# A change to a kernel

A Trainium2 kernel in raw Bass. Each change is traced through the code before it is run; then its result is given, and at the end why.

## The kernel

This version passes the check below.

~~~python
from contextlib import ExitStack
import concourse.bass as bass
from concourse import mybir
ALU = mybir.AluOpType
ACT = mybir.ActivationFunctionType
AX = mybir.AxisListType
F32 = mybir.dt.float32
BF16 = mybir.dt.bfloat16
P = 128
LN_EPS = 1e-5
MULT_FLOOR = 1e-7
PREFIX_FLOOR = 1e-7
LN_PREFIX_FLOOR = -16.11809565095832
RGLRU_C = 8.0
def sandwich_kernel(nc, x, a_param, ig_w, ig_b, ag_w, ag_b, gate_w, expert_bias,
                    w_up, w_down, shared_up, shared_down, out):
    B, T, D = x.shape
    H, BW, _ = ig_w.shape
    E, HID, _ = w_up.shape
    TOK = B * T
    NT = TOK // P
    GT = 4
    GW = GT * P
    NG = TOK // GW
    GPB = NG // B
    HT = E * HID // P
    SH = HID // 2
    NUP = HT + 2
    assert D == P and E * HID % P == 0 and NG == B * GPB and T == GPB * GW
    DOWN = []
    for j in range(HT):
        for e in range(E):
            lo, hi = max(0, e * HID - j * P), min(P, (e + 1) * HID - j * P)
            if lo < hi:
                DOWN.append((j, e, lo, hi))
    NBLK = len(DOWN)
    CHUNKS = [(HT, NUP), (0, 4), (4, 8), (8, HT)]
    POOL_SQ = (1, 3, 5, 9, HT, HT + 1)
    NPOOL = len(POOL_SQ)
    NPOOL_E = sum(k < HT for k in POOL_SQ)
    NROUTER = 17
    def ups_of(g, i):
        e = g + (i > 0)
        return [(e, k) for k in range(*CHUNKS[i])] if 0 <= e < NG else []
    x_dram = x.rearrange("b (c p) d -> p (b c) d", p=P)
    out_dram = out.rearrange("b (c p) d -> p (b c) d", p=P)
    with ExitStack() as ctx:
        def sb(name, shape, dt=F32):
            return ctx.enter_context(nc.sbuf_tensor(name, shape, dt))
        def ps(name, shape, dt=F32):
            return ctx.enter_context(nc.psum_tensor(name, shape, dt))
        def sem(name):
            return ctx.enter_context(nc.semaphore(name))
        psT = ps("psT", [P, GT, P])
        psF = ps("psF", [P, 512])
        psU = ps("psU", [P, 2, 512])
        psZ = ps("psZ", [P, 2, E, P])
        ident = sb("ident", [P, P])
        identb = sb("identb", [P, P], BF16)
        wgx = sb("wgx", [P, P])
        wga = sb("wga", [P, P])
        gate_nat = sb("gate_nat", [E, P])
        gateT = sb("gateT", [P, E])
        ebias = sb("ebias", [P, E])
        rank = sb("rank", [P, E])
        gw_nat = sb("gw_nat", [P, 2, BW])
        head = sb("head", [P, H])
        cols = sb("cols", [P, 16])
        wup_nat = sb("wup_nat", [P, HT, P])
        wdn_nat = sb("wdn_nat", [P, E * HID])
        sup_nat = sb("sup_nat", [SH, 2, P])
        sdn_nat = sb("sdn_nat", [P, HID])
        wupT = sb("wupT", [P, HT, P], BF16)
        wdT = sb("wdT", [P, NBLK, P], BF16)
        supT = sb("supT", [P, 2, SH])
        sdnT = sb("sdnT", [SH, 2, P])
        x_tok = sb("x_tok", [P, NT, P])
        xn_tok = sb("xn_tok", [P, 2, GT, P])
        xT = sb("xT", [P, NG, GW])
        gx = sb("gx", [P, NG, GW])
        la = sb("la", [P, B, T])
        mu = sb("mu", [P, NG, GW])
        Ls = sb("Ls", [P, B, T])
        qs = sb("qs", [P, B, T])
        hT = sb("hT", [P, 2, GW])
        x3T = sb("x3T", [P, 2, GW])
        x3b = sb("x3b", [P, 2, GW], BF16)
        gb = sb("gb", [P, 2, HT, GW], BF16)
        hs = sb("hs", [SH, 2, 2, GW])
        zs = sb("zs", [P, 2, E, P], BF16)
        fs = sb("fs", [P, 2, GT, P])
        ob = sb("ob", [P, 2, GT, P])
        st = sb("st", [P, NT, 6])
        mv = sb("mv", [P, 4, NT, 2])
        lnv = sb("lnv", [P, 4, NT])
        rstd = sb("rstd", [P, 4, NT])
        nmr = sb("nmr", [P, 4, NT])
        kk = sb("kk", [P, NT])
        er = sb("er", [P, GT, E])
        rt = sb("rt", [P, 12, GT, E])
        rm = sb("rm", [P, 4, GT])
        w2 = sb("w2", [P, NT, E])
        laf = la[:, :, :].rearrange("p b (g n) -> p (b g) n", n=GW)
        zeroc, epsc, onec, igb, agb, apar, sp4, sp8 = (cols[:, i:i + 1] for i in range(8))
        spt = cols[:, 8:13]
        s_x = [sem(f"s_xload{g}") for g in range(NG)]
        s_wg0 = sem("s_wg0")
        s_gates = sem("s_gates")
        s_wrt = sem("s_wrt")
        s_wup = sem("s_wup")
        s_wdn = sem("s_wdn")
        s_wsh = sem("s_wsh")
        s_id0 = sem("s_id0")
        s_id = sem("s_id")
        s_idb = sem("s_idb")
        s_const = sem("s_const")
        s_rank = sem("s_rank")
        s_sp = sem("s_sp")
        s_spd = sem("s_spd")
        s_wt = sem("s_wt")
        s_we = sem("s_we")
        s_wm = sem("s_wm")
        s_dv = sem("s_dv")
        s_rv = sem("s_rv")
        s_ln = sem("s_ln")
        s_st = [sem(f"s_st{k}") for k in range(4)]
        s_r = [sem(f"s_r{k}") for k in range(4)]
        s_nm = [sem(f"s_nm{k}") for k in range(4)]
        s_xn = sem("s_xn")
        s_xn3 = sem("s_xn3")
        s_xp = sem("s_xp")
        s_xT = sem("s_xT")
        s_z = sem("s_z")
        s_t = sem("s_t")
        s_ta = sem("s_ta")
        s_a2 = sem("s_a2")
        s_la = sem("s_la")
        s_u = sem("s_u")
        s_ym = sem("s_ym")
        s_m = sem("s_m")
        s_n = sem("s_n")
        s_L = sem("s_L")
        s_lq = sem("s_lq")
        s_q = sem("s_q")
        s_h = sem("s_h")
        s_hp = sem("s_hp")
        s_x2 = sem("s_x2")
        s_x3p = sem("s_x3p")
        s_x3 = sem("s_x3")
        s_x3b = sem("s_x3b")
        s_rt = sem("s_rlog")
        s_er = sem("s_er")
        s_w = sem("s_w")
        s_up = sem("s_up")
        s_relu = sem("s_relu")
        s_sqd = sem("s_sqd")
        s_sqp = sem("s_sqp")
        s_down = sem("s_down")
        s_zs = sem("s_zs")
        s_f = sem("s_f")
        s_fe = sem("s_fe")
        s_y = sem("s_y")
        s_kk = sem("s_kk")
        s_wgb = sem("s_wgb")
        s_o2 = sem("s_o2")
        s_out = [sem(f"s_out{k}") for k in range(2)]
        block = ctx.enter_context(nc.Block())
        def tiles(g):
            return slice(g * GT, (g + 1) * GT)
        PREP = [("up", 0, 4), ("up", 4, 8), ("up", 8, HT), ("down", 0, 4), ("down", 4, 8),
                ("down", 8, HT), ("small", 0, 5)]
        @block.sync
        def _(sp):
            for g in range(NG):
                sp.dma_start(x_tok[:, tiles(g), :], x_dram[:, tiles(g), :]).then_inc(s_x[g], 16)
            for g in range(NG):
                sp.wait_ge(s_o2, g + 1)
                sp.dma_start(out_dram[:, tiles(g), :], ob[:, g % 2, :, :]).then_inc(s_out[g % 2], 16)
            for k in range(2):
                sp.wait_ge(s_out[k], 16 * NG // 2)
        @block.gpsimd
        def _(pool):
            nc.gpsimd.memset(head[:, :], 1.0).then_inc(s_wg0, 1)
            nc.gpsimd.memset(ident[:, :], 0.0).then_inc(s_id0, 1)
            pool.wait_ge(s_id0, 1)
            nc.gpsimd.affine_select(out=ident[:, :], in_=ident[:, :], compare_op=ALU.not_equal, fill=1.0, base=0,
                                    pattern=[[-1, P]], channel_multiplier=1).then_inc(s_id, 1)
            pool.wait_ge(s_wg0, 1)
            nc.gpsimd.affine_select(out=head[:, :], in_=head[:, :], compare_op=ALU.is_ge, fill=0.0, base=0,
                                    pattern=[[-BW, H]], channel_multiplier=1).then_inc(s_wg0, 1)
            pool.wait_ge(s_wg0, 2)
            nc.gpsimd.affine_select(out=head[:, :], in_=head[:, :], compare_op=ALU.is_ge, fill=0.0, base=BW - 1,
                                    pattern=[[BW, H]], channel_multiplier=-1).then_inc(s_wg0, 1)
            for e in range(E):
                nc.gpsimd.memset(rank[:, e:e + 1], float(E - e)).then_inc(s_rank, 1)
            def normalise(k, g, done):
                pool.wait_ge(s_nm[k], g + 1)
                for i in range(GT):
                    t = g * GT + i
                    last = nc.gpsimd.tensor_scalar(xn_tok[:, g % 2, i, :], x_tok[:, t, :], rstd[:, k, t:t + 1],
                                                   nmr[:, k, t:t + 1], ALU.mult, ALU.add)
                last.then_inc(done, 1)
            for g in range(NG):
                if g >= 2:
                    pool.wait_ge(s_xp, g - 1)
                normalise(0, g, s_xn)
            pool.wait_ge(s_we, len(PREP))
            for n, (j, e, lo, hi) in enumerate(DOWN):
                if lo > 0:
                    nc.gpsimd.affine_select(out=wdT[:, n, :], in_=wdT[:, n, :], compare_op=ALU.is_ge, fill=0.0,
                                            base=-lo, pattern=[[0, P]], channel_multiplier=1).then_inc(s_wm, 1)
                if hi < P:
                    nc.gpsimd.affine_select(out=wdT[:, n, :], in_=wdT[:, n, :], compare_op=ALU.is_ge, fill=0.0,
                                            base=hi - 1, pattern=[[0, P]], channel_multiplier=-1).then_inc(s_wm, 1)
            def gate_input(g):
                pool.wait_ge(s_u, g + 1)
                pool.wait_ge(s_m, g + 1)
                nc.gpsimd.tensor_tensor(gx[:, g, :], gx[:, g, :], mu[:, g, :], ALU.mult).then_inc(s_n, 1)
            for g in range(GPB):
                gate_input(g)
            for g in range(-2, NG + 1):
                for i in range(GT):
                    c, d = g + 2, g - 1
                    if i == 0 and GPB <= g + 2 + GPB - 0 < NG:
                        gate_input(g + 2 + GPB)
                    if i == 3 and c < NG:
                        if c >= 2:
                            pool.wait_ge(s_x3p, c - 1)
                        normalise(2, c, s_xn3)
                    for e, k in ups_of(g, i):
                        if k in POOL_SQ:
                            pool.wait_ge(s_relu, NUP * e + k + 1)
                            v = gb[:, e % 2, k, :] if k < HT else hs[:, e % 2, k - HT, :]
                            nc.gpsimd.tensor_tensor(v, v, v, ALU.mult).then_inc(s_sqp, 1)
                    if i == 3 and d >= 0:
                        pool.wait_ge(s_y, d + 1)
                        if d >= 2:
                            pool.wait_ge(s_out[d % 2], 16 * (d // 2))
                        nc.gpsimd.tensor_tensor(ob[:, d % 2, :, :], fs[:, d % 2, :, :], x_tok[:, tiles(d), :],
                                                ALU.add).then_inc(s_o2, 1)
        @block.scalar
        def _(act):
            act.dma_start(gw_nat[:, 0, :], ig_w.rearrange("h i j -> (h i) j")).then_inc(s_gates, 16)
            act.dma_start(gw_nat[:, 1, :], ag_w.rearrange("h i j -> (h i) j")).then_inc(s_gates, 16)
            act.dma_start(apar, a_param.rearrange("(d o) -> d o", o=1)).then_inc(s_gates, 16)
            act.dma_start(igb, ig_b.rearrange("h (j o) -> (h j) o", o=1)).then_inc(s_gates, 16)
            act.dma_start(agb, ag_b.rearrange("h (j o) -> (h j) o", o=1)).then_inc(s_gates, 16)
            nc.scalar.preload_act_table_set("natural_log_exp_and_others")
            act.dma_start(wup_nat[:, :, :], w_up.rearrange("e h d -> (e h) d").rearrange("(j p) d -> p j d", p=P)
                          ).then_inc(s_wup, 16)
            act.dma_start(wdn_nat[:, :].rearrange("d (e h) -> d e h", e=E), w_down.rearrange("e d h -> d e h")
                          ).then_inc(s_wdn, 16)
            act.dma_start(sup_nat[:, :, :], shared_up.rearrange("(c p) d -> p c d", p=SH)).then_inc(s_wsh, 16)
            act.dma_start(sdn_nat[:, :], shared_down).then_inc(s_wsh, 16)
            act.dma_start(gate_nat[:, :], gate_w).then_inc(s_wrt, 16)
            act.dma_start(ebias[:, :], expert_bias.rearrange("(o e) -> o e", o=1).broadcast_to([P, E])
                          ).then_inc(s_wrt, 16)
            lncount = [0]
            def inv_std(k, g):
                act.wait_ge(s_st[k], g + 1)
                nc.scalar.activation(lnv[:, k, tiles(g)], mv[:, k, tiles(g), 1], ACT.Ln, bias=epsc).then_inc(s_ln, 1)
                lncount[0] += 1
                act.wait_ge(s_ln, lncount[0])
                nc.scalar.activation(rstd[:, k, tiles(g)], lnv[:, k, tiles(g)], ACT.Exp,
                                     scale=-0.5).then_inc(s_r[k], 1)
            def copy_xT(g):
                act.wait_ge(s_xp, g + 1)
                nc.scalar.copy(xT[:, g, :], psU[:, g % 2, :]).then_inc(s_xT, 1)
            act.wait_ge(s_const, 1)
            inv_std(0, 0)
            inv_std(0, 1)
            act.wait_ge(s_gates, 16 * 5)
            nc.scalar.activation(spt[:, 0:1], apar, ACT.Abs).then_inc(s_sp, 1)
            act.wait_ge(s_sp, 1)
            nc.scalar.activation(spt[:, 1:2], spt[:, 0:1], ACT.Exp, scale=-1.0).then_inc(s_sp, 1)
            act.wait_ge(s_sp, 2)
            nc.scalar.activation(spt[:, 3:4], spt[:, 1:2], ACT.Ln, bias=onec).then_inc(s_sp, 1)
            for g in range(2, NG):
                inv_std(0, g)
                if g >= NG - 4:
                    copy_xT(g - (NG - 4))
            act.wait_ge(s_spd, 5)
            nc.scalar.preload_act_table_set("exp_and_others")
            for g in range(NG):
                if g + 4 < NG:
                    copy_xT(g + 4)
                act.wait_ge(s_z, g + 1)
                zx = psZ[:, g % 2, 0:4, :].rearrange("p e d -> p (e d)")
                za = psZ[:, g % 2, 4:8, :].rearrange("p e d -> p (e d)")
                nc.scalar.activation(laf[:, g, :], za, ACT.Tanh, bias=agb, scale=0.5).then_inc(s_ta, 1)
                nc.scalar.activation(gx[:, g, :], zx, ACT.Tanh, bias=igb, scale=0.5).then_inc(s_t, 1)
                act.wait_ge(s_ta, g + 1)
                nc.scalar.activation(mu[:, g, :], laf[:, g, :], ACT.Exp, bias=sp8, scale=sp8).then_inc(s_a2, 1)
            for g in range(NG):
                act.wait_ge(s_ym, g + 1)
                nc.scalar.activation(mu[:, g, :], mu[:, g, :], ACT.Sqrt, scale=-0.25).then_inc(s_m, 1)
            nc.scalar.preload_act_table_set("natural_log_exp_and_others")
            def ratio(b):
                act.wait_ge(s_lq, b + 1)
                nc.scalar.activation(qs[:, b, 1:T], qs[:, b, 1:T], ACT.Exp).then_inc(s_q, 1)
            def relu(g, k):
                n = NUP * g + k
                act.wait_ge(s_up, n + 1)
                if g >= 2 and k == 0:
                    act.wait_ge(s_down, GT * (g - 1))
                if g >= 2 and k == HT:
                    act.wait_ge(s_f, GT * (g - 1))
                if k < HT:
                    nc.scalar.activation(gb[:, g % 2, k, :], psU[:, n % 2, :], ACT.Relu).then_inc(s_relu, 1)
                else:
                    nc.scalar.activation(hs[:, g % 2, k - HT, :], psU[0:SH, n % 2, :], ACT.Relu).then_inc(s_relu, 1)
            ratio(0)
            for g in range(-2, NG + 1):
                for i in range(GT):
                    t = GT * g + i
                    c, d = g + 2, g - 1
                    if i == 0 and 0 <= c - 1 < NG:
                        act.wait_ge(s_x3p, c)
                        if c - 1 >= 2:
                            act.wait_ge(s_up, NUP * (c - 2))
                        flat = psT[:, :, :].rearrange("p t d -> p (t d)")
                        nc.scalar.copy(x3T[:, (c - 1) % 2, :], flat).then_inc(s_x3, 1)
                        nc.scalar.copy(x3b[:, (c - 1) % 2, :], flat).then_inc(s_x3b, 1)
                    if i == 3 and c < NG:
                        inv_std(2, c)
                    for e, k in ups_of(g, i):
                        relu(e, k)
                    if 1 <= t <= NT:
                        u = t - 1
                        act.wait_ge(s_f, u + 1)
                        if u >= 2 * GT and u % GT == 0:
                            act.wait_ge(s_o2, u // GT - 1)
                        nc.scalar.copy(fs[:, (u // GT) % 2, u % GT, :], psF[:, 0:P]).then_inc(s_fe, 1)
                    if i == 0 and 0 <= c - 1 < NG:
                        act.wait_ge(s_rt, c)
                        if c - 1 >= 1:
                            act.wait_ge(s_w, c - 1)
                        nc.scalar.activation(er[:, :, :], psT[:, :, 0:E], ACT.Exp, scale=-1.0).then_inc(s_er, 1)
                    if i == 0 and c % 2 == 1 and (c + 1) // 2 < B:
                        ratio((c + 1) // 2)
                    if i == 1 and c < NG:
                        inv_std(1, c)
                    if i == 1 and d >= 0:
                        inv_std(3, d)
                    if i == 2 and d >= 0:
                        act.wait_ge(s_kk, d + 1)
                        for ii in range(GT):
                            u = d * GT + ii
                            v = fs[:, d % 2, ii, :]
                            last = nc.scalar.activation(v, v, ACT.Identity, bias=kk[:, u:u + 1],
                                                        scale=rstd[:, 3, u:u + 1])
                        last.then_inc(s_y, 1)
        @block.tensor
        def _(pe):
            def prepare(n):
                kind, lo, hi = PREP[n]
                if n >= 2:
                    pe.wait_ge(s_we, n - 1)
                dst = psT if n % 2 == 0 else psF[:, :].rearrange("p (t d) -> p t d", d=P)
                if kind == "up":
                    pe.wait_ge(s_wup, 16)
                    for j in range(lo, hi):
                        last = nc.tensor.transpose(dst[:, j - lo, :], wup_nat[:, j, :], ident[:, :])
                elif kind == "down":
                    pe.wait_ge(s_wdn, 16)
                    for j in range(lo, hi):
                        last = nc.tensor.transpose(dst[:, j - lo, :], wdn_nat[:, j * P:(j + 1) * P], ident[:, :])
                else:
                    pe.wait_ge(s_wsh, 32)
                    pe.wait_ge(s_wrt, 32)
                    for c in range(2):
                        nc.tensor.transpose(dst[:, c, 0:SH], sup_nat[:, c, :], ident[0:SH, 0:SH])
                        nc.tensor.transpose(dst[0:SH, 2 + c, :], sdn_nat[:, c * SH:(c + 1) * SH], ident[:, :])
                    last = nc.tensor.transpose(dst[:, 0, SH:SH + E], gate_nat[:, :], ident[0:E, 0:E])
                last.then_inc(s_wt, 1)
            def gates(g):
                pe.wait_ge(s_xT, g + 1)
                if g >= 2:
                    pe.wait_ge(s_t, g - 1)
                nc.tensor.matmul(psZ[:, g % 2, 0:4, :].rearrange("p e d -> p (e d)"), wgx[:, :], xT[:, g, :],
                                 start=True, stop=True)
                nc.tensor.matmul(psZ[:, g % 2, 4:8, :].rearrange("p e d -> p (e d)"), wga[:, :], xT[:, g, :],
                                 start=True, stop=True).then_inc(s_z, 1)
            def transpose_x(g):
                pe.wait_ge(s_xn, g + 1)
                if g >= 2:
                    pe.wait_ge(s_xT, g - 1)
                for i in range(GT):
                    last = nc.tensor.transpose(psU[:, g % 2, i * P:(i + 1) * P], xn_tok[:, g % 2, i, :], ident[:, :])
                last.then_inc(s_xp, 1)
            pe.wait_ge(s_id, 1)
            transpose_x(0)
            transpose_x(1)
            pe.wait_ge(s_wgb, 2)
            for g in range(NG):
                if g + 2 < NG:
                    transpose_x(g + 2)
                if g < len(PREP):
                    prepare(g)
                gates(g)
            def up(g, k):
                n = NUP * g + k
                if k == 0:
                    pe.wait_ge(s_x3b, g + 1)
                if n >= 2:
                    pe.wait_ge(s_relu, n - 1)
                else:
                    pe.wait_ge(s_xT, NG)
                if k < HT:
                    nc.tensor.matmul(psU[:, n % 2, :], wupT[:, k, :], x3b[:, g % 2, :],
                                     start=True, stop=True).then_inc(s_up, 1)
                else:
                    nc.tensor.matmul(psU[0:SH, n % 2, :], supT[:, k - HT, :], x3T[:, g % 2, :],
                                     start=True, stop=True).then_inc(s_up, 1)
            def down(t):
                g, i = divmod(t, GT)
                if i == 0:
                    pe.wait_ge(s_sqd, (HT - NPOOL_E) * (g + 1))
                    pe.wait_ge(s_sqp, NPOOL * g + NPOOL_E)
                if t >= 2:
                    pe.wait_ge(s_zs, t - 1)
                else:
                    pe.wait_ge(s_t, NG)
                if t == 0:
                    pe.wait_ge(s_wm, n_masked)
                m = 0
                started = set()
                while m < NBLK:
                    j, e, _, _ = DOWN[m]
                    both = m + 1 < NBLK and DOWN[m + 1][0] == j and DOWN[m + 1][1] // 4 == e // 4
                    c = 2 if both else 1
                    last = nc.tensor.matmul(psZ[:, t % 2, e:e + c, :].rearrange("p e d -> p (e d)"),
                                            gb[:, g % 2, j, i * P:(i + 1) * P],
                                            wdT[:, m:m + c, :].rearrange("p e d -> p (e d)"),
                                            start=e // 4 not in started, stop=m + c == NBLK, skip_group_check=True)
                    started.add(e // 4)
                    m += c
                last.then_inc(s_down, 1)
            def total(t):
                g, i = divmod(t, GT)
                if i == 0:
                    pe.wait_ge(s_sqp, NPOOL * (g + 1))
                pe.wait_ge(s_zs, t + 1)
                if t >= 1:
                    pe.wait_ge(s_fe, t)
                for e in range(E):
                    nc.tensor.matmul(psF[:, 0:P], identb[:, :], zs[:, t % 2, e, :], start=e == 0, stop=False)
                for c in range(2):
                    last = nc.tensor.matmul(psF[:, 0:P], hs[:, g % 2, c, i * P:(i + 1) * P], sdnT[:, c, :],
                                            start=False, stop=c == 1)
                last.then_inc(s_f, 1)
            n_masked = sum((lo > 0) + (hi < P) for _, _, lo, hi in DOWN)
            pe.wait_ge(s_idb, 1)
            pe.wait_ge(s_we, len(PREP))
            for g in range(-2, NG + 1):
                for i in range(GT):
                    t = GT * g + i
                    c = g + 2
                    ups = ups_of(g, i)
                    for e, k in ups[:2]:
                        up(e, k)
                    if 0 <= t < NT:
                        down(t)
                    for e, k in ups[2:]:
                        up(e, k)
                    if 1 <= t <= NT:
                        total(t - 1)
                    if i == 0 and 0 <= c - 1 < NG:
                        pe.wait_ge(s_x3b, c)
                        for ii in range(GT):
                            last = nc.tensor.matmul(psT[:, ii, 0:E], x3T[:, (c - 1) % 2, ii * P:(ii + 1) * P],
                                                    gateT[:, :], start=True, stop=True)
                        last.then_inc(s_rt, 1)
                    if i == 0 and c < NG:
                        pe.wait_ge(s_h, c + 1)
                        if c >= 1:
                            pe.wait_ge(s_er, c)
                        for ii in range(GT):
                            last = nc.tensor.transpose(psT[:, ii, :], hT[:, c % 2, ii * P:(ii + 1) * P], ident[:, :])
                        last.then_inc(s_hp, 1)
                    if i == 3 and c < NG:
                        pe.wait_ge(s_xn3, c + 1)
                        pe.wait_ge(s_x2, c + 1)
                        for ii in range(GT):
                            last = nc.tensor.transpose(psT[:, ii, :], xn_tok[:, c % 2, ii, :], ident[:, :])
                        last.then_inc(s_x3p, 1)
        @block.vector
        def _(dve):
            stc = [0]
            def bn(k, g, src):
                for i in range(GT):
                    last = nc.vector.bn_stats(st[:, g * GT + i, :], src(i))
                last.then_inc(s_dv, 1)
                stc[0] += 1
            def aggregate(k, g):
                dve.wait_ge(s_dv, stc[0])
                for i in range(GT):
                    last = nc.vector.bn_aggr(mv[:, k, g * GT + i, :], st[:, g * GT + i, :])
                last.then_inc(s_st[k], 1)
            def statistics(k, g, src):
                bn(k, g, src)
                aggregate(k, g)
            def neg_mean(k, g):
                dve.wait_ge(s_r[k], g + 1)
                return nc.vector.scalar_tensor_tensor(out=nmr[:, k, tiles(g)], in0=mv[:, k, tiles(g), 0], scalar=-1.0,
                                                      in1=rstd[:, k, tiles(g)], op0=ALU.mult, op1=ALU.mult
                                                      ).then_inc(s_nm[k], 1)
            nc.vector.memset(zeroc, 0.0)
            nc.vector.memset(onec, 1.0)
            nc.vector.memset(epsc, LN_EPS).then_inc(s_const, 1)
            nc.vector.memset(qs[:, :, 0:1], 0.0)
            nc.vector.memset(Ls[:, :, 0:1], -LN_PREFIX_FLOOR)
            dve.wait_ge(s_id, 1)
            nc.vector.tensor_copy(identb[:, :], ident[:, :]).then_inc(s_idb, 1)
            def gate_constants():
                dve.wait_ge(s_gates, 16 * 5)
                dve.wait_ge(s_wg0, 3)
                for n, w in enumerate((wgx, wga)):
                    nc.vector.tensor_tensor(w[:, :].rearrange("p (h j) -> p h j", h=H),
                                            gw_nat[:, n, :].unsqueeze(1).broadcast_to([P, H, BW]),
                                            head[:, :].unsqueeze(2).broadcast_to([P, H, BW]), ALU.mult
                                            ).then_inc(s_wgb, 1)
                nc.vector.tensor_scalar(igb, igb, 0.5, None, ALU.mult).then_inc(s_spd, 1)
                nc.vector.tensor_scalar(agb, agb, 0.5, None, ALU.mult).then_inc(s_spd, 1)
                dve.wait_ge(s_sp, 3)
                nc.vector.scalar_tensor_tensor(out=spt[:, 4:5], in0=apar, scalar=0.0, in1=spt[:, 3:4],
                                               op0=ALU.max, op1=ALU.add).then_inc(s_spd, 1)
                dve.wait_ge(s_spd, 3)
                nc.vector.tensor_scalar(sp4, spt[:, 4:5], -RGLRU_C / 2, None, ALU.mult).then_inc(s_spd, 1)
                nc.vector.tensor_scalar(sp8, spt[:, 4:5], -RGLRU_C, None, ALU.mult).then_inc(s_spd, 1)
            for g in range(NG):
                dve.wait_ge(s_x[g], 16)
                statistics(0, g, lambda i: x_tok[:, g * GT + i, :])
                if g >= 1:
                    neg_mean(0, g - 1)
                if g == 3:
                    gate_constants()
            neg_mean(0, NG - 1)
            def evacuate(n):
                kind, lo, hi = PREP[n]
                dve.wait_ge(s_wt, n + 1)
                src = psT if n % 2 == 0 else psF[:, :].rearrange("p (t d) -> p t d", d=P)
                if kind == "up":
                    nc.vector.tensor_copy(wupT[:, lo:hi, :], src[:, 0:hi - lo, :]).then_inc(s_we, 1)
                elif kind == "down":
                    for m, (j, e, _, _) in enumerate(DOWN):
                        if lo <= j < hi:
                            last = nc.vector.tensor_copy(wdT[:, m, :], src[:, j - lo, :])
                    last.then_inc(s_we, 1)
                else:
                    nc.vector.tensor_copy(supT[:, :, :], src[:, 0:2, 0:SH])
                    nc.vector.tensor_copy(sdnT[:, :, :], src[0:SH, 2:4, :])
                    nc.vector.tensor_copy(gateT[:, :], src[:, 0, SH:SH + E]).then_inc(s_we, 1)
            def prefix(b):
                dve.wait_ge(s_la, GPB * (b + 1))
                nc.vector.tensor_tensor_scan(Ls[:, b, 1:T], la[:, b, 0:T - 1], zeroc.broadcast_to([P, T - 1]),
                                             -LN_PREFIX_FLOOR, ALU.add, ALU.max).then_inc(s_L, 1)
                dve.wait_ge(s_L, b + 1)
                nc.vector.scalar_tensor_tensor(out=qs[:, b, 1:T], in0=Ls[:, b, 0:T - 1], scalar=-1.0,
                                               in1=la[:, b, 0:T - 1], op0=ALU.mult, op1=ALU.max).then_inc(s_lq, 1)
            dve.wait_ge(s_spd, 5)
            for g in range(NG):
                dve.wait_ge(s_t, g + 1)
                nc.vector.scalar_tensor_tensor(out=gx[:, g, :], in0=gx[:, g, :], scalar=1.0, in1=xT[:, g, :],
                                               op0=ALU.add, op1=ALU.mult).then_inc(s_u, 1)
                if g < len(PREP):
                    evacuate(g)
                dve.wait_ge(s_a2, g + 1)
                nc.vector.tensor_scalar(mu[:, g, :], mu[:, g, :], 1.0, -MULT_FLOOR, ALU.subtract,
                                        ALU.min).then_inc(s_ym, 1)
                nc.vector.tensor_scalar(laf[:, g, :], laf[:, g, :], sp4, sp4, ALU.mult, ALU.add).then_inc(s_la, 1)
                if g == GPB:
                    prefix(0)
            def scan(c):
                b, half = divmod(c, GPB)
                dve.wait_ge(s_q, b + 1)
                dve.wait_ge(s_n, c + 1)
                if half:
                    dve.wait_ge(s_h, c)
                if c >= 2:
                    dve.wait_ge(s_hp, c - 1)
                nc.vector.tensor_tensor_scan(hT[:, c % 2, :], qs[:, b, half * GW:(half + 1) * GW], gx[:, c, :],
                                             hT[:, (c - 1) % 2, GW - 1:GW] if half else 0.0,
                                             ALU.mult, ALU.add).then_inc(s_h, 1)
            def square(e, k):
                dve.wait_ge(s_relu, NUP * e + k + 1)
                v = gb[:, e % 2, k, :]
                nc.vector.tensor_tensor(v, v, v, ALU.mult).then_inc(s_sqd, 1)
            def router(g, n):
                def R(n):
                    return rt[:, n, :, :]
                def over_e(v):
                    return v.unsqueeze(2).broadcast_to([P, GT, E])
                def over_t(v):
                    return v.unsqueeze(1).broadcast_to([P, GT, E])
                tt = nc.vector.tensor_tensor
                if n == 0:
                    dve.wait_ge(s_er, g + 1)
                    ins = nc.vector.tensor_scalar(R(0), er[:, :, :], 1.0, None, ALU.add)
                else:
                    dve.wait_ge(s_rv, (NROUTER - 1) * g + n)
                if n == 1:
                    ins = nc.vector.reciprocal(R(1), R(0))
                if n == 2:
                    ins = tt(R(2), R(1), over_t(ebias[:, :]), ALU.add)
                pick, m = divmod(n - 3, 6)
                src, key, hot = 2 + 4 * pick, 3 + 4 * pick, 5 + 4 * pick
                if 3 <= n <= 13:
                    if m == 0:
                        ins = nc.vector.tensor_reduce(rm[:, 2 * pick, :], R(src), AX.X, ALU.max)
                    if m == 1:
                        ins = tt(R(key), R(src), over_e(rm[:, 2 * pick, :]), ALU.is_equal)
                    if m == 2:
                        ins = tt(R(key + 1), R(key), over_t(rank[:, :]), ALU.mult)
                    if m == 3:
                        ins = nc.vector.tensor_reduce(rm[:, 2 * pick + 1, :], R(key + 1), AX.X, ALU.max)
                    if m == 4:
                        ins = tt(R(hot), R(key + 1), over_e(rm[:, 2 * pick + 1, :]), ALU.is_equal)
                    if m == 5:
                        ins = nc.vector.scalar_tensor_tensor(out=R(6), in0=R(5), scalar=-3e38, in1=R(2),
                                                             op0=ALU.mult, op1=ALU.add)
                if n == 14:
                    ins = tt(R(10), R(5), R(9), ALU.add)
                if n == 15:
                    ins = tt(R(11), R(10), R(1), ALU.mult)
                if n == 16:
                    ins = tt(w2[:, tiles(g), :], R(11), R(11), ALU.mult)
                    ins.then_inc(s_w, 1)
                else:
                    ins.then_inc(s_rv, 1)
            dve.wait_ge(s_rank, E)
            dve.wait_ge(s_wrt, 32)
            prefix(1)
            for g in range(-2, NG + 1):
                for i in range(GT):
                    t = GT * g + i
                    c, d = g + 2, g - 1
                    if 0 <= t < NT:
                        dve.wait_ge(s_down, t + 1)
                        if i == 0:
                            dve.wait_ge(s_w, g + 1)
                        if t >= 2:
                            dve.wait_ge(s_f, t - 1)
                        nc.vector.tensor_tensor(zs[:, t % 2, :, :], psZ[:, t % 2, :, :],
                                                w2[:, t, :].unsqueeze(2).broadcast_to([P, E, P]),
                                                ALU.mult).then_inc(s_zs, 1)
                    steps = iter(range(6 * (i - 1), min(6 * i, NROUTER)) if i and 0 <= g + 1 < NG else ())
                    def route():
                        for n in steps:
                            router(g + 1, n)
                            break
                    if i == 0 and c < NG:
                        scan(c)
                    if i == 0 and g in (-2, -1):
                        prefix(g + 4)
                    if i == 1 and c < NG:
                        dve.wait_ge(s_hp, c + 1)
                        bn(1, c, lambda ii: psT[:, ii, :])
                        route()
                        aggregate(1, c)
                    route()
                    if 2 <= t <= NT + 1:
                        u = t - 2
                        dve.wait_ge(s_fe, u + 1)
                        ins = nc.vector.bn_stats(st[:, u, :], fs[:, (u // GT) % 2, u % GT, :])
                        if u % GT == GT - 1:
                            ins.then_inc(s_dv, 1)
                            stc[0] += 1
                            route()
                            aggregate(3, d)
                    if i == 2 and d >= 0:
                        neg_mean(3, d)
                        route()
                        dve.wait_ge(s_nm[3], d + 1)
                        nc.vector.tensor_tensor(kk[:, tiles(d)], nmr[:, 1, tiles(d)], nmr[:, 3, tiles(d)],
                                                ALU.add).then_inc(s_kk, 1)
                    if i == 2 and c < NG:
                        neg_mean(1, c)
                        for ii in range(GT):
                            u = c * GT + ii
                            last = nc.vector.scalar_tensor_tensor(out=x_tok[:, u, :], in0=psT[:, ii, :],
                                                                  scalar=rstd[:, 1, u:u + 1], in1=x_tok[:, u, :],
                                                                  op0=ALU.mult, op1=ALU.add)
                        last.then_inc(s_x2, 1)
                        route()
                        dve.wait_ge(s_x2, c + 1)
                        bn(2, c, lambda ii: x_tok[:, c * GT + ii, :])
                        route()
                        aggregate(2, c)
                    if i == 3 and c < NG:
                        neg_mean(2, c)
                    route()
                    for e, k in ups_of(g, i):
                        if k not in POOL_SQ:
                            square(e, k)
                            route()
                    for n in steps:
                        router(g + 1, n)
_INS = ['L0_attn_x', 'L0_attn_a_param', 'L0_attn_ig_w', 'L0_attn_ig_b', 'L0_attn_ag_w', 'L0_attn_ag_b',
        'L0_ffn_gate_w', 'L0_ffn_expert_bias', 'L0_ffn_w_up', 'L0_ffn_w_down', 'L0_ffn_shared_w_up',
        'L0_ffn_shared_w_down']
def kernel(**inputs):
    import numpy as _np
    import concourse.bacc as _bacc
    from concourse import mybir as _mybir
    from concourse.bass_utils import run_bass_kernel_spmd as _run
    nc = _bacc.Bacc("TRN2", target_bir_lowering=False, num_devices=1)
    arrays, args = {}, []
    for name in _INS:
        a = _np.ascontiguousarray(inputs[name])
        arrays[f"in_{name}_dram"] = a
        args.append(nc.dram_tensor(f"in_{name}_dram", a.shape, _mybir.dt.from_np(a.dtype), kind="ExternalInput").ap())
    shape = inputs['L0_attn_x'].shape
    args.append(nc.dram_tensor("out_0_dram", shape, _mybir.dt.float32, kind="ExternalOutput").ap())
    sandwich_kernel(nc, *args)
    r = _run(nc, [arrays], core_ids=[0])
    return r.results[0]["out_0_dram"]
~~~

## The check

Each version is built for the chip and then run in the instruction-level simulator with its race detector on. The run must end, and the outputs must be finite and agree with the reference within bounds. A version can fail by a data race, a semaphore race, a deadlock, NaN or inf, wrong values, a read of memory that it has not written, or a refusal by the build. The simulator fills memory that was never written with NaN and refuses most reads of bytes that still belong to an earlier tile.

## Change 1, to the kernel above

~~~diff
--- before.py
+++ after.py
@@ -55,6 +55,7 @@
         psF = ps("psF", [P, 512])
         psU = ps("psU", [P, 2, 512])
         psZ = ps("psZ", [P, 2, E, P])
+        logits = psF[:, P:2 * P].rearrange("p (t e) -> p t e", t=GT)[:, :, 0:E]
         ident = sb("ident", [P, P])
         identb = sb("identb", [P, P], BF16)
         wgx = sb("wgx", [P, P])
@@ -126,6 +127,7 @@
         s_st = [sem(f"s_st{k}") for k in range(4)]
         s_r = [sem(f"s_r{k}") for k in range(4)]
         s_nm = [sem(f"s_nm{k}") for k in range(4)]
+        s_xn0 = sem("s_xn0")
         s_xn = sem("s_xn")
         s_xn3 = sem("s_xn3")
         s_xp = sem("s_xp")
@@ -173,6 +175,15 @@
         def _(sp):
             for g in range(NG):
                 sp.dma_start(x_tok[:, tiles(g), :], x_dram[:, tiles(g), :]).then_inc(s_x[g], 16)
+            sp.dma_start(wup_nat[:, :, :], w_up.rearrange("e h d -> (e h) d").rearrange("(j p) d -> p j d", p=P)
+                         ).then_inc(s_wup, 16)
+            sp.dma_start(wdn_nat[:, :].rearrange("d (e h) -> d e h", e=E), w_down.rearrange("e d h -> d e h")
+                         ).then_inc(s_wdn, 16)
+            sp.dma_start(sup_nat[:, :, :], shared_up.rearrange("(c p) d -> p c d", p=SH)).then_inc(s_wsh, 16)
+            sp.dma_start(sdn_nat[:, :], shared_down).then_inc(s_wsh, 16)
+            sp.dma_start(gate_nat[:, :], gate_w).then_inc(s_wrt, 16)
+            sp.dma_start(ebias[:, :], expert_bias.rearrange("(o e) -> o e", o=1).broadcast_to([P, E])
+                         ).then_inc(s_wrt, 16)
             for g in range(NG):
                 sp.wait_ge(s_o2, g + 1)
                 sp.dma_start(out_dram[:, tiles(g), :], ob[:, g % 2, :, :]).then_inc(s_out[g % 2], 16)
@@ -200,7 +211,7 @@
                     last = nc.gpsimd.tensor_scalar(xn_tok[:, g % 2, i, :], x_tok[:, t, :], rstd[:, k, t:t + 1],
                                                    nmr[:, k, t:t + 1], ALU.mult, ALU.add)
                 last.then_inc(done, 1)
-            for g in range(NG):
+            for g in range(1, NG):
                 if g >= 2:
                     pool.wait_ge(s_xp, g - 1)
                 normalise(0, g, s_xn)
@@ -221,12 +232,8 @@
             for g in range(-2, NG + 1):
                 for i in range(GT):
                     c, d = g + 2, g - 1
-                    if i == 0 and GPB <= g + 2 + GPB - 0 < NG:
+                    if i == 0 and g + 2 + GPB < NG:
                         gate_input(g + 2 + GPB)
-                    if i == 3 and c < NG:
-                        if c >= 2:
-                            pool.wait_ge(s_x3p, c - 1)
-                        normalise(2, c, s_xn3)
                     for e, k in ups_of(g, i):
                         if k in POOL_SQ:
                             pool.wait_ge(s_relu, NUP * e + k + 1)
@@ -240,21 +247,12 @@
                                                 ALU.add).then_inc(s_o2, 1)
         @block.scalar
         def _(act):
+            nc.scalar.preload_act_table_set("natural_log_exp_and_others")
             act.dma_start(gw_nat[:, 0, :], ig_w.rearrange("h i j -> (h i) j")).then_inc(s_gates, 16)
             act.dma_start(gw_nat[:, 1, :], ag_w.rearrange("h i j -> (h i) j")).then_inc(s_gates, 16)
             act.dma_start(apar, a_param.rearrange("(d o) -> d o", o=1)).then_inc(s_gates, 16)
             act.dma_start(igb, ig_b.rearrange("h (j o) -> (h j) o", o=1)).then_inc(s_gates, 16)
             act.dma_start(agb, ag_b.rearrange("h (j o) -> (h j) o", o=1)).then_inc(s_gates, 16)
-            nc.scalar.preload_act_table_set("natural_log_exp_and_others")
-            act.dma_start(wup_nat[:, :, :], w_up.rearrange("e h d -> (e h) d").rearrange("(j p) d -> p j d", p=P)
-                          ).then_inc(s_wup, 16)
-            act.dma_start(wdn_nat[:, :].rearrange("d (e h) -> d e h", e=E), w_down.rearrange("e d h -> d e h")
-                          ).then_inc(s_wdn, 16)
-            act.dma_start(sup_nat[:, :, :], shared_up.rearrange("(c p) d -> p c d", p=SH)).then_inc(s_wsh, 16)
-            act.dma_start(sdn_nat[:, :], shared_down).then_inc(s_wsh, 16)
-            act.dma_start(gate_nat[:, :], gate_w).then_inc(s_wrt, 16)
-            act.dma_start(ebias[:, :], expert_bias.rearrange("(o e) -> o e", o=1).broadcast_to([P, E])
-                          ).then_inc(s_wrt, 16)
             lncount = [0]
             def inv_std(k, g):
                 act.wait_ge(s_st[k], g + 1)
@@ -277,13 +275,12 @@
             nc.scalar.activation(spt[:, 3:4], spt[:, 1:2], ACT.Ln, bias=onec).then_inc(s_sp, 1)
             for g in range(2, NG):
                 inv_std(0, g)
-                if g >= NG - 4:
-                    copy_xT(g - (NG - 4))
+            copy_xT(0)
             act.wait_ge(s_spd, 5)
             nc.scalar.preload_act_table_set("exp_and_others")
             for g in range(NG):
-                if g + 4 < NG:
-                    copy_xT(g + 4)
+                if g + 1 < NG:
+                    copy_xT(g + 1)
                 act.wait_ge(s_z, g + 1)
                 zx = psZ[:, g % 2, 0:4, :].rearrange("p e d -> p (e d)")
                 za = psZ[:, g % 2, 4:8, :].rearrange("p e d -> p (e d)")
@@ -321,10 +318,12 @@
                         flat = psT[:, :, :].rearrange("p t d -> p (t d)")
                         nc.scalar.copy(x3T[:, (c - 1) % 2, :], flat).then_inc(s_x3, 1)
                         nc.scalar.copy(x3b[:, (c - 1) % 2, :], flat).then_inc(s_x3b, 1)
-                    if i == 3 and c < NG:
+                    for n, (e, k) in enumerate(ups_of(g, i)):
+                        if i == 3 and n == 1 and c < NG:
+                            inv_std(2, c)
+                        relu(e, k)
+                    if i == 3 and c < NG and not ups_of(g, i):
                         inv_std(2, c)
-                    for e, k in ups_of(g, i):
-                        relu(e, k)
                     if 1 <= t <= NT:
                         u = t - 1
                         act.wait_ge(s_f, u + 1)
@@ -335,7 +334,7 @@
                         act.wait_ge(s_rt, c)
                         if c - 1 >= 1:
                             act.wait_ge(s_w, c - 1)
-                        nc.scalar.activation(er[:, :, :], psT[:, :, 0:E], ACT.Exp, scale=-1.0).then_inc(s_er, 1)
+                        nc.scalar.activation(er[:, :, :], logits, ACT.Exp, scale=-1.0).then_inc(s_er, 1)
                     if i == 0 and c % 2 == 1 and (c + 1) // 2 < B:
                         ratio((c + 1) // 2)
                     if i == 1 and c < NG:
@@ -382,7 +381,7 @@
                 nc.tensor.matmul(psZ[:, g % 2, 4:8, :].rearrange("p e d -> p (e d)"), wga[:, :], xT[:, g, :],
                                  start=True, stop=True).then_inc(s_z, 1)
             def transpose_x(g):
-                pe.wait_ge(s_xn, g + 1)
+                pe.wait_ge(s_xn if g else s_xn0, max(g, 1))
                 if g >= 2:
                     pe.wait_ge(s_xT, g - 1)
                 for i in range(GT):
@@ -393,11 +392,11 @@
             transpose_x(1)
             pe.wait_ge(s_wgb, 2)
             for g in range(NG):
+                gates(g)
                 if g + 2 < NG:
                     transpose_x(g + 2)
                 if g < len(PREP):
                     prepare(g)
-                gates(g)
             def up(g, k):
                 n = NUP * g + k
                 if k == 0:
@@ -466,15 +465,15 @@
                     if 1 <= t <= NT:
                         total(t - 1)
                     if i == 0 and 0 <= c - 1 < NG:
-                        pe.wait_ge(s_x3b, c)
+                        pe.wait_ge(s_x3, c)
                         for ii in range(GT):
-                            last = nc.tensor.matmul(psT[:, ii, 0:E], x3T[:, (c - 1) % 2, ii * P:(ii + 1) * P],
+                            last = nc.tensor.matmul(logits[:, ii, :], x3T[:, (c - 1) % 2, ii * P:(ii + 1) * P],
                                                     gateT[:, :], start=True, stop=True)
                         last.then_inc(s_rt, 1)
                     if i == 0 and c < NG:
                         pe.wait_ge(s_h, c + 1)
                         if c >= 1:
-                            pe.wait_ge(s_er, c)
+                            pe.wait_ge(s_x3b, c)
                         for ii in range(GT):
                             last = nc.tensor.transpose(psT[:, ii, :], hT[:, c % 2, ii * P:(ii + 1) * P], ident[:, :])
                         last.then_inc(s_hp, 1)
@@ -505,6 +504,12 @@
                 return nc.vector.scalar_tensor_tensor(out=nmr[:, k, tiles(g)], in0=mv[:, k, tiles(g), 0], scalar=-1.0,
                                                       in1=rstd[:, k, tiles(g)], op0=ALU.mult, op1=ALU.mult
                                                       ).then_inc(s_nm[k], 1)
+            def normalise(k, g):
+                for i in range(GT):
+                    t = g * GT + i
+                    last = nc.vector.tensor_scalar(xn_tok[:, g % 2, i, :], x_tok[:, t, :], rstd[:, k, t:t + 1],
+                                                   nmr[:, k, t:t + 1], ALU.mult, ALU.add)
+                return last
             nc.vector.memset(zeroc, 0.0)
             nc.vector.memset(onec, 1.0)
             nc.vector.memset(epsc, LN_EPS).then_inc(s_const, 1)
@@ -533,6 +538,9 @@
                 statistics(0, g, lambda i: x_tok[:, g * GT + i, :])
                 if g >= 1:
                     neg_mean(0, g - 1)
+                if g == 1:
+                    dve.wait_ge(s_nm[0], 1)
+                    normalise(0, 0).then_inc(s_xn0, 1)
                 if g == 3:
                     gate_constants()
             neg_mean(0, NG - 1)
@@ -563,12 +571,12 @@
                 dve.wait_ge(s_t, g + 1)
                 nc.vector.scalar_tensor_tensor(out=gx[:, g, :], in0=gx[:, g, :], scalar=1.0, in1=xT[:, g, :],
                                                op0=ALU.add, op1=ALU.mult).then_inc(s_u, 1)
-                if g < len(PREP):
-                    evacuate(g)
                 dve.wait_ge(s_a2, g + 1)
                 nc.vector.tensor_scalar(mu[:, g, :], mu[:, g, :], 1.0, -MULT_FLOOR, ALU.subtract,
                                         ALU.min).then_inc(s_ym, 1)
                 nc.vector.tensor_scalar(laf[:, g, :], laf[:, g, :], sp4, sp4, ALU.mult, ALU.add).then_inc(s_la, 1)
+                if g < len(PREP):
+                    evacuate(g)
                 if g == GPB:
                     prefix(0)
             def scan(c):
@@ -689,6 +697,11 @@
                         aggregate(2, c)
                     if i == 3 and c < NG:
                         neg_mean(2, c)
+                        route()
+                        if c >= 2:
+                            dve.wait_ge(s_x3p, c - 1)
+                        dve.wait_ge(s_nm[2], c + 1)
+                        normalise(2, c).then_inc(s_xn3, 1)
                     route()
                     for e, k in ups_of(g, i):
                         if k not in POOL_SQ:
~~~

### Trace

1. Hunks in order.
- `logits`: new view of `psF[:, P:2*P]`, shape [128, 4, 8] with step 32 when E is 8.
- `s_xn0`: new semaphore.
- SP issues the weight loads that ACT issued (`s_wup`, `s_wdn`, `s_wsh`, `s_wrt`).
- Pool: stage-0 `normalise` starts at g=1; the `gate_input` condition is shorter; `normalise(2, c)` is removed.
- ACT: table preload is first; weight loads removed; `copy_xT` staggered; `inv_std(2, c)` after the first relu of i==3; `er` reads `logits`.
- PE: `transpose_x` waits changed; `gates(g)` moved before `transpose_x(g + 2)` and `prepare(g)`; router matmuls write `logits` after `s_x3`; the hT transposes wait on `s_x3b`.
- DVE: its own `normalise`, for stage 0 g=0 and stage 2; `evacuate` after the `laf` step.

2. Sizes. `prefix(0)`, `prefix(1)` and `prefix(g + 4)` at g=-2,-1 give B=4. `divmod(c, GPB)` with the carry on `half` fits GPB=2, so NG=8. `POOL_SQ` holds 9 beside HT, so HT is at least 10.

3. Moved loads. Each semaphore keeps its total: `s_wup` 16, `s_wdn` 16, `s_wsh` 32, `s_wrt` 32, and waits are for full totals. SP issues them before its first `s_o2` wait. Closed.

4. Stage-0 counts. Pool g=1 brings `s_xn` to 1, and g=7 to 7. `pe.wait_ge(s_xn if g else s_xn0, max(g, 1))` waits s_xn0>=1 for g=0, s_xn>=1 for g=1, s_xn>=7 for g=7. DVE at g==1 has run `neg_mean(0, 0)` behind s_r[0]>=1, then waits s_nm[0]>=1 before reading `nmr`. Slot 0 is rewritten by Pool g=2 behind `pool.wait_ge(s_xp, g - 1)`, s_xp>=1. Counts and data agree.

5. Could the prologue deadlock? ACT runs `inv_std(0, 0..7)`, then `copy_xT(0)` on s_xp>=1, which PE gives before `s_wgb`. PE `gates(0)` needs s_xT>=1. ACT g=0 does `copy_xT(1)` (s_xp>=2, already issued) and waits s_z>=1. PE then does `transpose_x(2)` with s_xT>=1, `prepare(0)`, and `gates(1)` with s_xT>=2.
At a middle g=3, `copy_xT(4)` needs `transpose_x(4)`, issued in PE trip 2. `prepare(3)` needs s_we>=2, from `evacuate(1)`, which follows s_a2>=2 and s_wt>=2; both come from PE trip 1. `gates(3)` needs s_t>=2. At g=7 there is no copy and no preparation. No cycle. `gate_constants` needs s_sp>=3, and ACT does those three steps before `inv_std(0, 2)`, which waits only for statistics already issued.

6. psU in the prologue: `transpose_x(g)` waits s_xT>=g-1, so the bank's previous copy has ended. psT and psF preparation slots wait for s_we>=n-1. Moving `evacuate` later on DVE only delays the signal. Closed.

7. Stage-2 `normalise` on DVE. For c=0 and 1, xn_tok was last read by `transpose_x(6)` and `transpose_x(7)`; DVE has waited s_t>=8, whose tanh follows `copy_xT(7)`, which followed s_xp>=8. For c>=2 `dve.wait_ge(s_x3p, c - 1)` covers the PE read of c-2. `x_tok` is covered by s_x2>=c+1, `nmr` by s_nm[2]>=c+1. Pool's later x_tok read waits `s_y`, which follows `s_kk` and so the x2 writes. The extra `route()` only takes the next router step, each guarded by `s_rv`.

8. Deadlock at i==3? ACT does the first relu (k=8), then `inv_std(2, c)`, which needs `aggregate(2, c)` from DVE at i==2. PE up(8) and up(9) need relus 6 and 7 only, then `down(t)`. DVE reaches `neg_mean(2, c)` after zs(t), satisfied by that `down(t)`. At g=-2 ups_of gives e=-1, empty, and the `not ups_of(g, i)` branch runs `inv_std`. With HT at least 10, n==1 always exists otherwise. At g=6, c=8 and neither fires. Closed.

9. psT after the move. The hT transposes wait s_x3b>=c, so both ACT copies of c-1 are complete; DVE's reads ended at s_x2, before the xn transposes. x3T is read by the router matmuls after s_x3>=c, the copy that writes it. The overwrite two groups later waits on `s_up` of later matmuls on the in-order PE. Closed.

10. What is legal about `logits`? ACT reading PSUM fp32 is allowed; each matmul writes [128, 8] inside one bank. `psF` is 512 fp32, 2 KiB: exactly one bank. Byte overlap: total writes columns 0..127; logits lie at 128..255. Disjoint bytes.

11. Accumulation bits. The Trainium skill's PSUM page says a `first_mm` clears the bits of the whole bank over the quadrants written. Would a router `start=True` break an open `total` group? PE runs all of `total(t - 1)` to `stop` before the router matmuls, and the next total begins with `start=e == 0`. No group is open across them, and clearing leaves data. Values survive.

12. The bank itself. The same page says TensorE writing and ScalarE reading one bank × quadrant collide even on disjoint columns, raise an error and spoil the read. At g=1, i=0: t=4, c=3. PE issues `total(3)`, whose last matmul raises s_f to 4. ACT then does `nc.scalar.copy(fs[...], psF[:, 0:P])` behind s_f>=4. Does PE wait for that copy before the router matmuls? Its only wait is `pe.wait_ge(s_x3, c)`, s_x3>=3, raised by the ACT copy at the start of i==0, before the relus and the fs copy. So four matmuls into `psF` follow `total(3)` directly, while ACT starts reading that bank. No wait on s_fe>=4 lies between. It repeats at t=8 up to t=24.

13. Second pair: ACT's `er` activation reads `logits` after s_rt. PE's next `total(4)` waits s_fe>=4, raised by the fs copy before `er`, and s_zs>=5; neither is after `er`. So total(4) writing the bank is also unordered with that read, though PE first does hT transposes, ups and `down(5)`, so overlap is less likely. In the version before, psF was handed strictly between `s_f` and `s_fe`, and the logits sat in psT, guarded by `s_x3b` and `s_er`.

14. Logits rewrite: the previous `er` precedes the x3 copy on ACT's FIFO, and PE waits that copy's s_x3. Closed on bytes.

15. Weighing. Counts, slots, byte-level hazards and deadlock close. What remains is the PSUM bank conflict of step 12, which begins on the signal of `total(3)` with nothing holding PE back; step 13 is the weaker second. If only byte overlap were judged, nothing else found would stop the version. The forecast is a data race through the shared psF bank.

Verdict before the run: it fails with a data race (chance of passing: 36 in 100).

### Result

The version failed with a data race.

~~~text
PsumBankConflict: PSUM bank conflict (core 0): Activation READ(psF) and the earlier PE WRITE(psF) both use PSUM bank 1, partitions 0-31, and nothing orders them: the earlier instruction is PE instruction #237 and engine Activation is only synchronized with PE instructions through #233.
Prior Instruction I-1254 :  PE Matmult out=[dt.float32@psF_set+224:[[512, 128], [1, 8]]] in=[dt.float32@gateT_set:[[8, 128], [1, 8]], dt.float32@x3T_set+384:[[1024, 128], [1, 128]]] start_tensor_calc=True stop_tensor_calc=True tile_size=(128, 128) tile_position=(0, 0)  update:S[s_rlog]++1
Current Instruction I-526 : ACT TensorCopy wait:S[s_f]>=4 out=[dt.float32@fs_set+384:[[1024, 128], [1, 128]]] in=[dt.float32@psF_set:[[512, 128], [1, 128]]]  update:S[s_fe]++1
~~~

## Trying a fix

Step 12 found this fault: I-1254 is a router matmul writing `logits` at column 224, the fourth tile, and I-526 is the fs copy of u=3 behind s_f>=4. The copy knows PE only through #233, total(3)'s end, not #237. Step 13's `er` read against the next total is the same slip, mended too.

~~~diff
--- before.py
+++ after.py
@@ -440,4 +440,5 @@
                 if i == 0:
                     pe.wait_ge(s_sqp, NPOOL * (g + 1))
+                    pe.wait_ge(s_er, min(g + 2, NG))
                 pe.wait_ge(s_zs, t + 1)
                 if t >= 1:
@@ -467,4 +468,6 @@
                     if i == 0 and 0 <= c - 1 < NG:
                         pe.wait_ge(s_x3, c)
+                        if t >= 1:
+                            pe.wait_ge(s_fe, t)
                         for ii in range(GT):
                             last = nc.tensor.matmul(logits[:, ii, :], x3T[:, (c - 1) % 2, ii * P:(ii + 1) * P],
~~~

The copy of u=t-1 raises s_fe to t before the router writes, and `er` raises s_er to g+2 before total(4g) writes; the last group needs only NG. ACT reaches both without later PE work, so no cycle appears. The first two router groups have no total between them, but s_x3 follows the earlier `er` on ACT. The residual risk is a second fault in the reordered prologue or the DVE `normalise`, which were traced without one. Chance of passing: 88 in 100.

The patched version passed the check.

The pass confirms that the wait on `s_fe` orders the router matmuls after the fs copy, and so cures the fault; the patched version was not run on a chip. It gives up the overlap of that copy with those matmuls and with the PE work queued behind them.

"the same slip, mended too" is false: `total(4)` already followed the `er` read, through a relu wait. The `s_er` wait only restates that order, and no run tested it alone.

## Why change 1 failed

The deciding rule is on the Trainium skill's PSUM page: two engines on one bank and quadrant collide even at disjoint columns. It measured an error status and mostly wrong reads where such accesses overlap, so on a chip the fs copy can come back wrong.

Before the change the router logits lay in `psT`, another bank, which they shared with the hT and xn transposes, and PE reached `psF` again only through the next total's wait on `s_fe`.

The trace in hindsight. The forecast before the run was right, and step 12 decided it. Its range to t=24 agrees with the code: c=8 at g=6.

Step 13 is false, and with it the remark in step 15 that the bank conflict has a weaker second part. Step 13 looked only at the waits inside `total(4)`. Before `total(4)`, PE issues the rest of the ups of i=1, and `up(2, 2)` waits `s_relu`>=2*NUP+1, which `relu(2, 0)` raises. That relu follows `er` in ACT's in-order queue, so `total(4)` was already ordered after the read of `logits`, by the same kind of argument as step 14. The pair is not in the message, and the `s_er` wait in the patched version states that order directly.

Step 2's NG=8, B=4 and GPB=2 were inferred from the code, since the shapes are not printed; the `x3T` row of 1024 and `psF_set+224` agree with the tile sizes used. The failing result tests the closed deadlock and slot steps only up to the fs copy at which it stopped, but the pass of the patched version agrees with them.

To carry over. When a PSUM result is moved into spare columns of a bank that another engine evacuates, order the two engines' accesses by bank and quadrant: check that a wait, or a chain of waits and in-order queues, puts each access after the other engine's earlier one has completed, not only that the columns are disjoint.
